# A change to a kernel

A Trainium2 kernel in raw Bass. Each change is traced through the code before it is run; then its result is given, and at the end why.

## The inputs

The reference program's inputs, by name, type and shape:

~~~text
L0_attn_hidden_states: float32 [2, 2048, 256]
L0_attn_wq: float32 [256, 1024]
L0_attn_wk: float32 [256, 1024]
L0_attn_wv: float32 [256, 1024]
L0_attn_wo: float32 [1024, 256]
L0_attn_rel_bias: float32 [32, 16]
L0_ffn_gate_w: float32 [8, 256]
L0_ffn_gate_b: float32 [8]
L0_ffn_expert_w: float32 [8, 256, 256]
L0_ffn_expert_b: float32 [8, 256]
~~~

## The kernel

This version passes the check below. Parts that the changes do not touch are left out, as marked.

~~~python
import numpy as np
import concourse.bass as bass
from concourse import mybir
from contextlib import ExitStack
B, S, D = 2, 2048, 256
H, DK = 16, 64
PAIRS = H // 2
NEG = -3.0e38
BUCKETS = 32
E = 8
KT = D // 128
TT = S // 128
QC = 512
CHUNKS = S // QC
QT = QC // 128
KC = S // 512
BAND = 3 * 128
EPS = 1e-5
M_UNIT = 256.0
STEPS = B * CHUNKS * TT
BAND_STEPS = [3, 5, 8, 10, 13, 15]
BUCKET_FROM = [0, 1, 2, 3, 4, 5, 6, 7, 8, 12, 16, 23, 32, 46, 64, 91]
M_ROW = 32
SEL = 11 + TT * TT // 4
ROWS = SEL + 128
W_UNIT = 64.0
def key_tiles(c):
    near = [j for j in range(QT * c - 1, QT * c + QT + 1) if 0 <= j < TT]
    order = [j for j in range(TT) if j not in near]
    for n, j in enumerate(near):
        order.insert(BAND_STEPS[n], j)
    return order
def band_span(c, j):
    lo, hi = max(128 * (j - 1), QC * c), min(128 * (j + 2), QC * (c + 1))
    return (lo - QC * c, hi - QC * c, lo - 128 * (j - 1)) if lo < hi else None
def mixed(i, kc):
    return -4 <= 4 * kc - i <= 1
def variant(c, j):
    return min(max(j - QT * c - 1, 0), 4)
PIECES = QT * KC
AHEAD = 5
LAST_PRE = TT - 1 - AHEAD
SUMS = TT - 1
YJ = QT // 2
RING = 8
SLOTS = B * CHUNKS
FILLS = 3 * 4
G_ALL = SLOTS * PAIRS
FF = E * KT
LN_STEPS = 2 * TT + 7
JOBS = {1: ("den", 0), 2: ("proj", 0), 4: ("proj", 1), 6: ("proj", 2), 8: ("inv", 0), 11: ("max", 0), 12: ("y", 0), 14: ("y", 1),
        15: ("proj", 3)}
INV_AT, REST_AT, HIGH_AT, LOW_AT = 4, 6, 9, 10
WO_AT = 15
INV_UNIT = 512.0
SQ = 16
def piece_of(u):
    return u // KC, u % KC
def jobs_of(g):
    out = []
    for s, (kind, n) in sorted(JOBS.items()):
        if kind == "proj":
            if g % CHUNKS == CHUNKS - 1:
                continue
            n += 4 * (g % CHUNKS)
        out.append((s, kind, n))
    return out
def shape_tables():
    rp = np.arange(-255, 256)
    bucket = np.array([max(n for n in range(16) if BUCKET_FROM[n] <= abs(r)) + 16 * (r > 0) for r in rp])
    hot = (np.arange(BUCKETS)[:, None] == bucket[None, :]).astype(np.float32)
    onehot = np.zeros((BUCKETS, 2, 512), np.float32)
    onehot[:, 0, :511] = hot[:, ::-1]
    onehot[:, 1, :511] = hot
    rows = np.zeros((128, ROWS), np.float32)
    r = np.arange(128) % 64
    for t in range(QT):
        rows[:, t] = (r < 2 * QT) & (r % QT == t)
    for n in range(5):
        rows[:, QT + n] = ((r < 2 * QT) & (r % QT < n)) + M_UNIT * (r == M_ROW)
    rows[:, 9] = r < QT
    rows[:, 10] = (QT <= r) & (r < 2 * QT)
    for i in range(TT):
        for kc in range(KC):
            rows[:, 11 + KC * i + kc] = 4 * kc - i >= 2
    for n in range(4):
        rows[n, SEL:] = (np.arange(128) // 64 == n % 2) / INV_UNIT
    return onehot, rows, np.eye(128, dtype=np.float32)
def layer(nc, x, w_pairs, wo, rel_bias, gate_wT, gate_b, expert_wT, expert_bT, onehot, rows, eye, out, w_scratch, t_scratch):
    f32, f16 = mybir.dt.float32, mybir.dt.float16
    ACT, ALU, AX = mybir.ActivationFunctionType, mybir.AluOpType, mybir.AxisListType
    ctx = ExitStack()
    with ctx:
        def sb(name, shape, dt):
            return ctx.enter_context(nc.sbuf_tensor(name, shape, dt))
        def pb(name, shape, dt):
            return ctx.enter_context(nc.psum_tensor(name, shape, dt))
        def sem(name):
            return ctx.enter_context(nc.semaphore(name))
# ... lines 100 to 103 left out
        ek = sb("ek", [128, 5, 128], f16)
        eq = sb("eq", [128, 2, QC], f16)
# ... lines 106 to 117 left out
        sel = sb("sel", [4, 128], f16)
# ... lines 119 to 128 left out
        mpart = sb("mpart", [128, CHUNKS, 2, QT, KC, 2], f32)
        msum = sb("msum", [128, 2 * QT, KC], f32)
        tick = sb("tick", [1, PIECES], f32)
        mcol = sb("mcol", [128, 2 * QT], f32)
        mrow = sb("mrow", [2 * QT, 128], f16)
        rowc = sb("rowc", [128, ROWS], f32)
        far = sb("far", [128, 6, H], f32)
        far16 = sb("far16", [128, H], f16)
        farv = sb("farv", [128, 2, H + 2], f32)
        rb = sb("rb", [BUCKETS, 3, H], f32)
        stats = sb("stats", [128, TT, 6], f32)
        mv = sb("mv", [128, TT, 2], f32)
        var = sb("var", [128, TT], f32)
        std = sb("std", [128, TT], f32)
        rstd = sb("rstd", [128, TT], f32)
        newton = sb("newton", [128, TT], f32)
        psums = sb("psums", [128, KT, TT // 4], f32)
        pooled = sb("pooled", [128, KT], f32)
        gwT = sb("gwT", [128, KT, E], f32)
# ... lines 148 to 150 left out
        qh, ql, kh, kl = [[qk[:, S * (2 * n + b):S * (2 * n + b + 1)] for b in range(B)] for n in range(4)]
# ... lines 152 to 160 left out
        st = pb("st", [128, 4, 512], f32)
# ... lines 162 to 167 left out
        set_v = sem("set_v")
# ... lines 169 to 189 left out
        far_set = sem("far_set")
# ... lines 191 to 195 left out
        m_in = sem("m_in")
        st_ready = sem("st_ready")
# ... lines 198 to 239 left out
        NBAND = sum(band_span(c, j) is not None for c in range(CHUNKS) for j in range(TT)) * B
        GROUPS = TT // 4
        def step_of(n):
            g, s = divmod(n % STEPS, TT)
            return g, s, key_tiles(g % CHUNKS)[s]
        def band_of(n):
            g, s, j = step_of(n)
            return band_span(g % CHUNKS, j)
        def sums_before(i, n):
            g, s = divmod(n, TT)
            return (i * SLOTS + g + 1) * SUMS + max(s, 1)
        def piece_at(s):
            return 1 + (s + AHEAD) // TT, (s + AHEAD) % TT
        @block.sync
        def _(sp):
# ... lines 255 to 257 left out
            sp.dma_start(hot, onehot).then_inc(consts_in, 16)
            sp.dma_start(rowc[:, :], rows).then_inc(consts_in, 16)
            sp.dma_start(rb[:, 0, :], rel_bias).then_inc(rel_in, 16)
            sp.dma_start(rb[:, 1, :], rel_bias[15:16, :].broadcast_to((BUCKETS, H))).then_inc(rel_in, 16)
            sp.dma_start(far[:, 0, :], rel_bias[31:32, :].broadcast_to((128, H))).then_inc(rel_in, 16)
            sp.dma_start(far[:, 1, :], rel_bias[15:16, :].broadcast_to((128, H))).then_inc(rel_in, 16)
            sp.dma_start(w3[:, :, :, :].rearrange("p n k c -> p (n k c)"), w_pairs[0, :, :]).then_inc(w_in, 16)
            sp.dma_start(gwT[:, :, :], gate_wT.rearrange("(k p) e -> p k e", p=128)).then_inc(consts_in, 16)
# ... lines 266 to 268 left out
            sp.dma_start(w_scratch, by_dist).then_inc(scratch_out, 16)
            sp.wait_ge(scratch_out, 16)
            for n in range(2):
                for to, heads in ((0, H), (H, 2)):
                    src = w_scratch[:, n, 127:127 + BAND]
                    src = bass.AP(src.tensor, src.offset, [[1024, heads], [-1, 128], [1, BAND]])
                    sp.dma_start(t_scratch[n, to:to + heads, :, :], src).then_inc(tables_out, 16)
            sp.wait_ge(tables_out, 64)
            sp.dma_start(t2f[:, :, :], t_scratch[1, 0:2, :, :].rearrange("h p u -> p h u")).then_inc(t2_in, 16)
            def max_in(G, g):
                sp.wait_ge(m_row, G + 1)
                for h in range(2):
                    sp.dma_start(eq[64 * h + M_ROW:64 * h + M_ROW + 1, g % 2, :].rearrange("p (t q) -> p t q", q=128),
                                 mrow[QT * h:QT * h + QT, :]).then_inc(m_in, 16)
            def inverse_in(G):
                sp.wait_ge(den_row, G + 1)
                for h in range(2):
                    sp.dma_start(den_c[32 * h:32 * h + 32, :], den_s[64 * h:64 * h + 1, :].rearrange("o (a b) -> o a b", b=SQ)).then_inc(den_in, 16)
                sp.wait_ge(inv_hi, G + 1)
                sp.wait_ge(inv_lo, G + 1)
                sp.wait_ge(inv_ready, G + 1)
                for n in range(2):
                    for h in range(2):
                        sp.dma_start(inv_r[2 * n + h:2 * n + h + 1, :].rearrange("o (a b) -> o a b", b=SQ),
                                     inv16[32 * h:32 * h + 32, n, :]).then_inc(inv_in, 16)
            max_in(0, 0)
            with sp.Fori(0, PAIRS) as i:
                sp.wait_ge(band_in, i * NBAND + 1)
                sp.dma_start(t1[:, :, :], t_scratch[0, bass.ds(2 * i, 2), :, :].rearrange("h p u -> p h u")).then_inc(t1_in, 16)
                sp.wait_ge(w_lo, i + 1)
                sp.wait_ge(w_hi, i + 1)
                sp.dma_start(w3[:, :, :, :].rearrange("p n k c -> p (n k c)"),
                             w_pairs[bass.ds(i + 1, 1), :, :].rearrange("a p n -> p (a n)")).then_inc(w_in, 16)
                sp.wait_ge(tab_set, 3 * i + 3)
                sp.dma_start(t2f[:, :, :], t_scratch[1, bass.ds(2 * i + 2, 2), :, :].rearrange("h p u -> p h u")).then_inc(t2_in, 16)
                sp.wait_ge(wo_lo, i + 1)
                sp.dma_start(wo_s[:, :], wo[bass.ds(i * 128, 128), :]).then_inc(wo_in, 16)
                for g in range(SLOTS):
                    inverse_in(i * SLOTS + g)
                    max_in(i * SLOTS + g + 1, (g + 1) % SLOTS)
            inverse_in(G_ALL)
            sp.wait_ge(y_ready, YJ * G_ALL + 1)
            sp.wait_ge(exp_done, STEPS * PAIRS + 4)
            sp.wait_ge(pv_done, STEPS * PAIRS + RING)
            sp.wait_ge(sum_p, (G_ALL + 1) * SUMS)
            sp.wait_ge(m_in, 32 * (G_ALL + 1))
            sp.wait_ge(lo_v, 8 * (B * PAIRS + 1))
            for b in range(B):
                sp.dma_start(xr[:, TT * b:TT * b + TT, :], x[b, :, :].rearrange("(t p) d -> p t d", p=128)).then_inc(xr_in[b], 16)
                if b == 0:
                    sp.dma_start(ewf, expert_wT.rearrange("(k p) n -> p k n", p=128)).then_inc(ew_in, 16)
            for b in range(B):
                sp.wait_ge(res, (2 * b + 2) * TT)
                sp.dma_start(out[b, :, :].rearrange("(t p) d -> p t d", p=128), xr[:, TT * b:TT * b + TT, :]).then_inc(out_done, 16)
            sp.wait_ge(out_done, 16 * B)
        @block.gpsimd
        def _(pool):
            nc.gpsimd.memset(ones[:, :], 1.0).then_inc(set_pool, 1)
            nc.gpsimd.memset(unit[:, :], 1.0 / INV_UNIT).then_inc(set_pool, 1)
            nc.gpsimd.memset(wo16[:, :, :], 0.0).then_inc(wo_lo, 1)
            pool.wait_ge(tr_ready, B * GROUPS)
            nc.gpsimd.memset(acc[1][:, :, :], 1.0).then_inc(sum_p, SUMS)
            def rest_of_inverse(G):
                pool.wait_ge(inv_hi, G + 1)
                nc.gpsimd.tensor_tensor(inv16[:, 1, :], inv_c[:, :], inv16[:, 0, :], ALU.subtract).then_inc(inv_lo, 1)
            with pool.Fori(0, PAIRS) as i:
                for n in range(STEPS):
                    g, s, _ = step_of(n)
                    G = i * SLOTS + g
                    if s == 0:
                        continue
                    pool.wait_ge(exp_done, i * STEPS + n + 3)
                    if s == 1:
                        pool.wait_ge(den_ready, G + 1)
                        a = prob[:, (n - 1) % RING, :, :]
                    else:
                        pool.wait_ge(sum_p, (G + 1) * SUMS + s - 1)
                        a = acc[g % 2][:, :, :]
                    nc.gpsimd.tensor_tensor(acc[g % 2][:, :, :], a, prob[:, n % RING, :, :], ALU.add).then_inc(sum_p, 1)
                    if s == REST_AT:
                        rest_of_inverse(G)
            rest_of_inverse(G_ALL)
        @block.tensor
        def _(pe):
            def transposes(k):
                for g in range(GROUPS):
                    n = k * GROUPS + g
                    pe.wait_ge(xn_ready, n + 1)
                    if n >= 2:
                        pe.wait_ge(xh_a, KT * (n - 1))
                        pe.wait_ge(xl_v, KT * (n - 1))
                    for a in range(KT):
                        for t in range(4):
                            last = nc.tensor.transpose(st[:, 2 * (g % 2) + a, 128 * t:128 * t + 128],
                                                       xn[g % 2][:, D * t + 128 * a:D * t + 128 * a + 128], ident[:, :])
                    last.then_inc(tr_ready, 1)
            def project(b, f, bank):
                if f < 8:
# ... lines 367 to 370 left out
                else:
                    for t in range(4):
                        at = S * b + 128 * (4 * (f - 8) + t)
                        terms = [(t_[:, k, at:at + 128], w[:, 2, k, :]) for k in range(KT) for w, t_ in ((wh, xh), (wl, xh), (wh, xl))]
                        for n, (t_, w) in enumerate(terms):
                            last = nc.tensor.matmul(bank[:, 128 * t:128 * t + 128], t_, w, start=(n == 0), stop=(n == len(terms) - 1))
                last.then_inc(fill, 1)
            def scores_wait(i, n):
                g, s, j = step_of(n)
                b, c = divmod(g, CHUNKS)
                G = i * SLOTS + n // TT
                if s == 0:
                    pe.wait_ge(m_in, (G + 1) * 32)
                    if g < 2:
                        pe.wait_ge(far_set, (i + n // STEPS) * 4 + 2 * g + 2)
                    if c == 0:
                        P = i * B + n // (CHUNKS * TT)
                        pe.wait_ge(lo_v, P * 8 + 8)
                pe.wait_ge(exp_done, i * STEPS + n + 1)
            def scores(n):
                g, s, j = step_of(n)
                b, c = divmod(g, CHUNKS)
                keys, queries = slice(128 * j, 128 * j + 128), slice(QC * c, QC * c + QC)
                terms = [(kh[b][:, keys], qh[b][:, queries]), (kh[b][:, keys], ql[b][:, queries]),
                         (kl[b][:, keys], qh[b][:, queries]), (ek[:, variant(c, j), :], eq[:, g % 2, :])]
                for r, (w, t) in enumerate(terms):
                    for h in range(2):
                        last = nc.tensor.matmul(st[:, 2 * (n % 2) + h, :], w[64 * h:64 * h + 64, :], t[64 * h:64 * h + 64, :],
                                                start=(r == 0), stop=(r == len(terms) - 1))
                last.then_inc(st_ready, 1)
            def piece(G, g, u):
                b, c = divmod(g, CHUNKS)
                t, kc = piece_of(u)
                pe.wait_ge(pre_used, 2 * (G * PIECES + u) + 2)
                at = 128 * (QT * c + t)
                for h in range(2):
                    last = nc.tensor.matmul(pre[:, h, :], qh[b][64 * h:64 * h + 64, at:at + 128],
                                            kh[b][64 * h:64 * h + 64, 512 * kc:512 * kc + 512], start=True, stop=True)
                last.then_inc(pre_ready, 1)
            def maxima(G):
                pe.wait_ge(m_col, G + 1)
                nc.tensor.transpose(pm[0:2 * QT, 0:128], mcol[:, :], ident[:, :]).then_inc(m_tr, 1)
            def values(i, n):
                g, s, j = step_of(n)
                pe.wait_ge(exp_done, i * STEPS + n + 3)
                if s == 0:
                    pe.wait_ge(o_out, i * SLOTS + g + 1)
                    if g % CHUNKS == 0:
                        pe.wait_ge(v_a, (i * B + g // CHUNKS) * 4 + 4)
                for h in range(2):
                    last = nc.tensor.matmul(po[64 * h:64 * h + 64, :], v[:, g // CHUNKS, j, 64 * h:64 * h + 64],
                                            prob[:, n % RING, h, :], start=(s == 0), stop=(s == TT - 1))
                last.then_inc(pv_done, 1)
            def denominators(G, g):
                pe.wait_ge(sum_p, (G + 1) * SUMS)
                for h in range(2):
                    last = nc.tensor.matmul(pm[64 * h:64 * h + 64, :], unit[:, :], acc[(g + 1) % 2][:, h, :], start=True, stop=True)
                last.then_inc(den_ready, 1)
            def inverses(G):
                pe.wait_ge(inv_in, 64 * (G + 1))
                nc.tensor.matmul(pm[:, :], sel[:, :], inv_r[:, :], start=True, stop=True).then_inc(inv_ready, 1)
            def output(G, t, loads):
                if t == 0:
                    pe.wait_ge(o_lo, G + 1)
                    if loads is not None:
                        pe.wait_ge(wo_lo, loads)
                for n in range(2):
                    at = 128 * (2 * t + n)
                    terms = [(o16[:, 0, at:at + 128], wo16[:, 0, :]), (o16[:, 0, at:at + 128], wo16[:, 1, :]),
                             (o16[:, 1, at:at + 128], wo16[:, 0, :])]
                    for r, (o, w) in enumerate(terms):
                        last = nc.tensor.matmul(pm[:, D * n:D * n + D], o, w, start=(r == 0), stop=(r == len(terms) - 1))
                last.then_inc(y_ready, 1)
            def bank_left(i, g, job):
                s, kind, n = job
                G = i * SLOTS + g
# ... lines 447 to 462 left out
            pe.wait_ge(consts_in, 16 * 6)
            pe.wait_ge(set_v, 1)
            for n in range(2):
                nc.tensor.matmul(pre[0:H, n, :], rb[:, 2, :], hot[:, n, :], start=True, stop=True).then_inc(dist_ready, 1)
            for b in range(B):
                transposes(b)
# ... lines 469 to 472 left out
            for f in range(FILLS):
                if f >= 4:
                    if f < 12:
                        pe.wait_ge(lo_v, min(f - 3, 8))
                project(0, f, st[:, f % 4, :])
            pe.wait_ge(dist_out, 2)
            pe.wait_ge(hi_a, 8)
            for u in range(PIECES):
                piece(0, 0, u)
            maxima(0)
            pe.wait_ge(v_a, 4)
            for n in range(2):
                scores_wait(0, n)
                scores(n)
            for u in range(AHEAD):
                piece(1, 1, u)
            pe.wait_ge(set_pool, 2)
            pe.wait_ge(set_v, 14)
            with pe.Fori(0, PAIRS) as i:
                before = (SLOTS - 1, jobs_of(SLOTS - 1)[-1])
                def next_piece(n):
                    g, s, _ = step_of(n)
                    ahead, u = piece_at(s)
                    to = g + ahead
                    if u == 0 and to % CHUNKS == 0:
                        pe.wait_ge(hi_a, (i * B + g // CHUNKS + 1) * 8 + 8)
                    piece(i * SLOTS + to, to % SLOTS, u)
                def jobs(n, before):
                    g, s, _ = step_of(n)
                    G = i * SLOTS + g
                    for at, kind, k in jobs_of(g):
                        if at != s:
                            continue
                        if before[0] > g:
                            bank_left(i - 1, *before) if before[1][1] != "max" else pe.wait_ge(m_row, G + 1)
                        else:
                            bank_left(i, *before)
                        before = (g, (at, kind, k))
                        if kind == "proj":
                            if k == 0 and g == CHUNKS:
                                pe.wait_ge(w_hi, i + 2)
                                pe.wait_ge(w_lo, i + 2)
                            project(1 - g // CHUNKS, k, pm[:, :])
                        elif kind == "den":
                            denominators(G, g)
                        elif kind == "inv":
                            inverses(G)
                        elif kind == "y":
                            output(G, k, (i + 1) if g == 0 else (i + 2))
                        else:
                            maxima(G + 1)
                    return before
                for n in range(0, STEPS, 2):
                    next_piece(n)
                    for m in (n + 2, n + 3):
                        scores_wait(i, m)
                        scores(m)
                    next_piece(n + 1)
                    before = jobs(n, before)
                    values(i, n)
                    values(i, n + 1)
                    before = jobs(n + 1, before)
            pe.wait_ge(y_add, G_ALL * YJ + 1)
            denominators(G_ALL, 0)
            pe.wait_ge(den_row, G_ALL + 1)
            inverses(G_ALL)
            pe.wait_ge(o_lo, G_ALL + 1)
            for t in range(YJ):
                if t:
                    pe.wait_ge(y_add, G_ALL * YJ + t + 1)
                output(G_ALL, t, None)
            pe.wait_ge(y_add, (G_ALL + 1) * YJ + 1)
            def back(b, t):
                n = b * CHUNKS + t
                pe.wait_ge(ff_acc, (n + 1) * FF)
                if n:
                    pe.wait_ge(ft_out, n)
                for a in range(4):
                    for k in range(KT):
                        last = nc.tensor.transpose(pre[:, a // 2, D * (a % 2) + 128 * k:D * (a % 2) + 128 * k + 128],
                                                   accf[t % 2][:, k, 128 * a:128 * a + 128], ident[:, :])
                last.then_inc(ft_ready, 1)
            for b in range(B):
                if b:
# ... lines 557 to 559 left out
                for k in range(KT):
                    last = nc.tensor.matmul(pm[0:1, 0:E], pooled[:, k:k + 1], gwT[:, k, :], start=(k == 0), stop=(k == KT - 1))
                last.then_inc(g_log, 1)
                pe.wait_ge(gv, b * 11 + 11)
                nc.tensor.matmul(pm[:, 0:E], ones[0:1, :], g1[0:1, 7, :], start=True, stop=True).then_inc(g_bc, 1)
                pe.wait_ge(ew_hi, 1)
                pe.wait_ge(ew_lo, 1)
                pe.wait_ge(xh_a, (B + b + 1) * KT * GROUPS)
                pe.wait_ge(xl_v, (B + b + 1) * KT * GROUPS)
                for t in range(CHUNKS):
                    for m in range(FF):
# ... lines 571 to 576 left out
                        for r, (w, a) in enumerate(terms):
                            last = nc.tensor.matmul(st[:, n % 4, :], w, a, start=(r == 0), stop=(r == len(terms) - 1))
                        last.then_inc(ff_ready, 1)
                    if t:
                        back(b, t - 1)
                back(b, CHUNKS - 1)
        @block.scalar
        def _(act):
            def ln_sqrt(k):
                act.wait_ge(ln_add, k + 1)
                nc.scalar.activation(std[:, :], var[:, :], ACT.Sqrt).then_inc(ln_sq, 1)
            def high_tokens(k):
                for g in range(GROUPS):
                    act.wait_ge(tr_ready, k * GROUPS + g + 1)
                    for a in range(KT):
                        at = S * (k % B) + 512 * g
                        act.activation(xh[:, a, at:at + 512], st[:, 2 * (g % 2) + a, :], ACT.Copy,
                                       accum_out=psums[:, a, g:g + 1]).then_inc(xh_a, 1)
            def split_weights(k):
                act.wait_ge(w_in, 16 * (k + 1))
                nc.scalar.activation(wh[:, :, :, :], w3[:, :, :, :], ACT.Copy, scale=W_UNIT).then_inc(w_hi, 1)
            def high(b, f, bank, P):
                act.wait_ge(fill, P * FILLS + f + 1)
                if f < 8:
                    t = f % 4
                    dst = (qh if f < 4 else kh)[b][:, QC * t:QC * t + QC]
                    nc.scalar.activation(dst, bank, ACT.Copy, scale=1.0 / W_UNIT).then_inc(hi_a, 1)
                else:
                    nc.scalar.activation(v[:, b, 4 * (f - 8):4 * (f - 8) + 4, :].rearrange("p t d -> p (t d)"), bank,
                                         ACT.Copy, scale=1.0 / W_UNIT).then_inc(v_a, 1)
            def max_row(G):
                act.wait_ge(m_tr, G + 1)
                nc.scalar.activation(mrow[:, :], pm[0:2 * QT, 0:128], ACT.Copy, scale=-1.0 / M_UNIT).then_inc(m_row, 1)
            def probs(i, n, bands):
                g, s, _ = step_of(n)
                if band_of(n):
                    bands += 1
                    act.wait_ge(band_in, i * NBAND + bands + 1)
                else:
                    act.wait_ge(st_ready, i * STEPS + n + 1)
                act.wait_ge(pv_done, i * STEPS + n + 1)
                was = n - RING
                act.wait_ge(sum_p, sums_before(i, was))
                nc.scalar.activation(prob[:, n % RING, :, :], st[:, 2 * (n % 2):2 * (n % 2) + 2, :], ACT.Exp).then_inc(exp_done, 1)
                return bands
            def out_of_psum(i, g):
                act.wait_ge(pv_done, i * STEPS + (g + 1) * TT + RING)
                act.wait_ge(o_norm, i * SLOTS + g + 1)
                nc.scalar.activation(o_raw[:, :], po[:, :], ACT.Copy).then_inc(o_out, 1)
            def sums_of_psum(G):
                act.wait_ge(den_ready, G + 2)
                act.wait_ge(inv_ready, G + 1)
                nc.scalar.activation(den_s[:, :], pm[:, :], ACT.Copy).then_inc(den_row, 1)
            def high_inverse(G):
                act.wait_ge(den_inv, G + 1)
                act.wait_ge(inv_ready, G + 1)
                nc.scalar.activation(inv16[:, 0, :], inv_c[:, :], ACT.Copy).then_inc(inv_hi, 1)
            def high_output(G):
                act.wait_ge(o_norm, G + 1)
                act.wait_ge(y_ready, G * YJ + 1)
                nc.scalar.activation(o16[:, 0, :], pm[:, :], ACT.Copy).then_inc(o_hi, 1)
            def split_wo(k):
                act.wait_ge(wo_in, 16 * (k + 1))
                act.wait_ge(y_ready, (k * SLOTS + 1) * YJ + 1)
                nc.scalar.activation(wo16[:, 0, :], wo_s[:, :], ACT.Copy, scale=W_UNIT).then_inc(wo_hi, 1)
            act.wait_ge(dist_ready, 2)
# ... lines 643 to 655 left out
            with act.Fori(0, PAIRS) as i:
                bands = 0
                def rest(n):
                    g, s, _ = step_of(n)
                    G = i * SLOTS + g
# ... lines 661 to 705 left out
        def _(dve):
            def statistics(k, src, b):
                base = k * LN_STEPS
                for t in range(TT):
                    nc.vector.bn_stats(stats[:, t, :], src[:, TT * b + t, :]).then_inc(lnv, 1)
                dve.wait_ge(lnv, base + TT)
                for t in range(TT):
                    nc.vector.bn_aggr(mv[:, t, :], stats[:, t, :]).then_inc(lnv, 1)
                dve.wait_ge(lnv, base + 2 * TT)
                nc.vector.tensor_scalar(var[:, :], mv[:, :, 1], EPS, None, ALU.add).then_inc(ln_add, 1)
                dve.wait_ge(ln_sq, k + 1)
                nc.vector.reciprocal(rstd[:, :], std[:, :]).then_inc(lnv, 1)
                dve.wait_ge(lnv, base + 2 * TT + 1)
                nc.vector.tensor_tensor(newton[:, :], rstd[:, :], rstd[:, :], ALU.mult).then_inc(lnv, 1)
                dve.wait_ge(lnv, base + 2 * TT + 2)
                nc.vector.tensor_tensor(newton[:, :], newton[:, :], var[:, :], ALU.mult).then_inc(lnv, 1)
                dve.wait_ge(lnv, base + 2 * TT + 3)
                nc.vector.tensor_scalar(newton[:, :], newton[:, :], -0.5, 1.5, ALU.mult, ALU.add).then_inc(lnv, 1)
                dve.wait_ge(lnv, base + 2 * TT + 4)
                nc.vector.tensor_tensor(rstd[:, :], rstd[:, :], newton[:, :], ALU.mult).then_inc(lnv, 1)
                dve.wait_ge(lnv, base + 2 * TT + 5)
            def low_tokens(k, g):
                for a in range(KT):
                    n = (k * GROUPS + g) * KT + a
                    at = S * (k % B) + 512 * g
                    dve.wait_ge(xh_a, n + 1)
                    nc.vector.tensor_tensor(xl[:, a, at:at + 512], st[:, 2 * (g % 2) + a, :], xh[:, a, at:at + 512],
                                            ALU.subtract).then_inc(xl_v, 1)
            def normalise(k, ln, src, b):
                for g in range(GROUPS):
                    if k * GROUPS + g >= 2:
                        dve.wait_ge(tr_ready, k * GROUPS + g - 1)
                    for t in range(4):
                        a = 4 * g + t
                        last = nc.vector.tensor_scalar(xn[g % 2][:, D * t:D * t + D], src[:, TT * b + a, :], mv[:, a, 0:1],
                                                       rstd[:, a:a + 1], ALU.subtract, ALU.mult)
                    last.then_inc(xn_ready, 1)
                    if g:
                        low_tokens(k, g - 1)
                low_tokens(k, GROUPS - 1)
                dve.wait_ge(xn_ready, (k + 1) * GROUPS)
                nc.vector.memset(g1[0:1, 6, 0:1], 0.0).then_inc(lnv, 1)
                dve.wait_ge(lnv, ln * LN_STEPS + 2 * TT + 6)
                nc.vector.memset(g1[0:1, 6, 1:2], 0.0).then_inc(lnv, 1)
            def residual(ln, r, b):
                for t in range(TT):
                    a = TT * b + t
                    last = nc.vector.tensor_scalar(y[:, a, :], y[:, a, :], mv[:, t, 0:1], rstd[:, t:t + 1], ALU.subtract, ALU.mult)
                last.then_inc(lnv, 1)
                dve.wait_ge(lnv, ln * LN_STEPS + 2 * TT + 6)
                dve.wait_ge(xr_in[b], 16)
                for t in range(TT):
                    a = TT * b + t
                    nc.vector.tensor_tensor(xr[:, a, :], xr[:, a, :], y[:, a, :], ALU.add).then_inc(res, 1)
                dve.wait_ge(res, r * TT + TT)
                nc.vector.memset(g1[0:1, 6, 1:2], 0.0).then_inc(lnv, 1)
            def low_weights(k):
                dve.wait_ge(w_hi, k + 1)
                nc.vector.scalar_tensor_tensor(wl[:, :, :, :], w3[:, :, :, :], W_UNIT, wh[:, :, :, :],
                                               ALU.mult, ALU.subtract).then_inc(w_lo, 1)
            def far_rows(pair, buf):
                for h in range(2):
                    nc.vector.tensor_scalar(eq[64 * h:64 * h + 32, buf, :].rearrange("p (t q) -> p t q", q=128),
                                            rowc[64 * h:64 * h + 32, 0:QT].unsqueeze(2).broadcast_to((32, QT, 128)),
                                            farv[64 * h:64 * h + 32, 0, bass.ds(2 * pair + h, 1)], None, ALU.mult).then_inc(far_set, 1)
            def pair_table(pair, k):
                dve.wait_ge(t2_in, 16 * (k + 1))
                nc.vector.tensor_copy(tab[:, :, 3:6, :], t2f[:, :, :].rearrange("p h (n u) -> p h n u", u=128)).then_inc(tab_set, 1)
                for h in range(2):
                    one = farv[:, 1, bass.ds(2 * pair + h, 1)]
                    nc.vector.tensor_scalar(tab[:, h, 6:9, :].rearrange("p n u -> p (n u)"), ones[:, 0:1].broadcast_to((128, BAND)),
                                            one, None, ALU.mult).then_inc(tab_set, 1)
                    nc.vector.tensor_scalar(mpart[:, :, h, :, :, 1].rearrange("p c t k -> p c (t k)"),
                                            rowc[:, 11:SEL].rearrange("p (c n) -> p c n", c=CHUNKS), one, None, ALU.mult).then_inc(far_add, 1)
            def low(b, f, bank, P):
                t = f % 4
                dve.wait_ge(hi_a, P * 8 + f + 1)
                hi = (qh if f < 4 else kh)[b][:, QC * t:QC * t + QC]
                lo = (ql if f < 4 else kl)[b][:, QC * t:QC * t + QC]
                nc.vector.scalar_tensor_tensor(lo, bank, 1.0 / W_UNIT, hi, ALU.mult, ALU.subtract).then_inc(lo_v, 1)
            def piece_max(G, g, u, first=False):
                c = g % CHUNKS
# ... lines 788 to 793 left out
                if near:
                    nc.vector.memset(tick[0:1, u:u + 1], 0.0)
                    for h in range(2):
                        nc.vector.tensor_tensor_reduce(pre[:, h, :], pre[:, h, :], tab[:, h, at:at + 4, :].rearrange("p n u -> p (n u)"),
                                                       1.0, NEG, ALU.add, ALU.max, mpart[:, c, h, t, kc:kc + 1, 0]).then_inc(pre_used, 1)
                else:
                    nc.vector.reduce_max(mpart[:, c, :, t, kc, 0], pre[:, :, :], AX.X).then_inc(pre_used, 2)
# ... lines 801 to 805 left out
            def band(i, n, bands):
                span = band_of(n)
                if not span:
                    return bands
                lo, hi, at = span
                dve.wait_ge(st_ready, i * STEPS + n + 1)
                if bands == 0:
                    dve.wait_ge(t1_in, 16 * (i + 1))
                o = st[:, 2 * (n % 2):2 * (n % 2) + 2, lo:hi]
                nc.vector.tensor_tensor(o, o, t1[:, :, at:at + hi - lo], ALU.add).then_inc(band_in, 1)
                return bands + 1
            def invert(G):
                dve.wait_ge(den_in, 32 * (G + 1))
                nc.vector.reciprocal(inv_c[:, :], den_c[:, :]).then_inc(den_inv, 1)
            def normalise_output(G):
                dve.wait_ge(inv_ready, G + 2)
                dve.wait_ge(o_out, G + 1)
                nc.vector.tensor_tensor(pm[:, :], o_raw[:, :], pm[:, :], ALU.mult).then_inc(o_norm, 1)
            def low_output(G):
                dve.wait_ge(o_hi, G + 1)
                nc.vector.tensor_tensor(o16[:, 1, :], pm[:, :], o16[:, 0, :], ALU.subtract).then_inc(o_lo, 1)
            def low_wo(k):
                dve.wait_ge(wo_hi, k + 1)
                nc.vector.scalar_tensor_tensor(wo16[:, 1, :], wo_s[:, :], W_UNIT, wo16[:, 0, :], ALU.mult, ALU.subtract).then_inc(wo_lo, 1)
            def add_output(G, g, t):
                at = ((g - 1) % SLOTS) * QT + 2 * t
                dve.wait_ge(y_ready, G * YJ + t + 2)
                dve.wait_ge(y_zero, 1)
                to = y[:, at:at + 2, :].rearrange("p a d -> p (a d)")
                nc.vector.scalar_tensor_tensor(to, pm[:, :], 1.0 / W_UNIT, to, ALU.mult, ALU.add).then_inc(y_add, 1)
            dve.wait_ge(rel_in, 64)
            dve.wait_ge(consts_in, 16 * 6)
            nc.vector.tensor_tensor(rb[:, 2, :], rb[:, 0, :], rb[:, 1, :], ALU.subtract).then_inc(set_v, 1)
            nc.vector.tensor_tensor(far[:, 2, :], far[:, 0, :], far[:, 1, :], ALU.subtract).then_inc(set_v, 1)
            dve.wait_ge(set_v, 2)
            nc.vector.tensor_copy(far16[:, :], far[:, 2, :]).then_inc(set_v, 1)
            dve.wait_ge(set_v, 3)
            nc.vector.tensor_copy(far[:, 3, :], far16[:, :]).then_inc(set_v, 1)
            dve.wait_ge(set_v, 4)
            nc.vector.tensor_tensor(far[:, 4, :], far[:, 2, :], far[:, 3, :], ALU.subtract).then_inc(set_v, 1)
            dve.wait_ge(set_v, 5)
            nc.vector.tensor_scalar(far[:, 5, :], far[:, 3, :], rowc[:, 9:10], None, ALU.mult).then_inc(set_v, 1)
            dve.wait_ge(set_v, 6)
            for to, heads in ((0, H), (H, 2)):
                nc.vector.scalar_tensor_tensor(farv[:, 0, to:to + heads], far[:, 4, 0:heads], rowc[:, 10:11],
                                               far[:, 5, 0:heads], ALU.mult, ALU.add).then_inc(set_v, 1)
                nc.vector.tensor_copy(farv[:, 1, to:to + heads], far[:, 2, 0:heads]).then_inc(set_v, 1)
            nc.vector.tensor_copy(ek[:, :, :], rowc[:, QT:QT + 5].unsqueeze(2).broadcast_to((128, 5, 128))).then_inc(set_v, 1)
            nc.vector.memset(eq[:, :, :], 0.0).then_inc(set_v, 1)
            nc.vector.tensor_copy(sel[:, :], rowc[0:4, SEL:ROWS]).then_inc(set_v, 1)
            nc.vector.memset(tab[:, :, 0:3, :], 0.0).then_inc(set_v, 1)
            low_weights(0)
            for b in range(B):
                dve.wait_ge(x_in[b], 16)
                statistics(b, y, b)
                normalise(b, b, y, b)
            dve.wait_ge(set_v, 14)
            dve.wait_ge(set_pool, 1)
            far_rows(0, 0)
            pair_table(0, 0)
            for f in range(8):
                low(0, f, st[:, f % 4, :], 0)
            dve.wait_ge(lnv, B * LN_STEPS)
            nc.vector.memset(y[:, :, :], 0.0).then_inc(y_zero, 1)
            dve.wait_ge(y_zero, 1)
            nc.vector.memset(o_raw[:, :], 0.0).then_inc(o_out, 1)
# ... lines 872 to 880 left out
            with dve.Fori(0, PAIRS) as i:
                bands = 0
                def next_maximum(n):
                    g, s, _ = step_of(n)
                    G = i * SLOTS + g
                    ahead, u = piece_at(s)
                    if u == 0 and g == SLOTS - 2:
                        dve.wait_ge(m_col, G + 2)
                        pair_table(i + 1, i + 1)
                        dve.wait_ge(tab_set, 3 * i + 6)
                        dve.wait_ge(far_add, 2 * i + 4)
                    piece_max(G + ahead, (g + ahead) % SLOTS, u)
                def rest(n):
                    g, s, _ = step_of(n)
                    G = i * SLOTS + g
                    if s == 4 and g == 0:
                        dve.wait_ge(st_ready, i * STEPS + 2)
                        far_rows(i, 1)
                    if s == 4 and g == SLOTS - 1:
                        dve.wait_ge(st_ready, i * STEPS + (SLOTS - 1) * TT)
                        far_rows(i + 1, 0)
                    if s == 0 and g == CHUNKS - 1:
# ... lines 903 to 930 left out
            dve.wait_ge(ew_hi, 1)
            nc.vector.scalar_tensor_tensor(ewl, ewf, W_UNIT, ewh, ALU.mult, ALU.subtract).then_inc(ew_lo, 1)
            dve.wait_ge(y_add, (G_ALL + 1) * YJ + 1)
            for b in range(B):
                statistics(B + 3 * b, y, b)
# ... lines 936 to 941 left out
                dve.wait_ge(g_log, b + 1)
                nc.vector.scalar_tensor_tensor(g1[0:1, 1, :], pm[0:1, 0:E], 1.0 / S, g1[0:1, 0, :], ALU.mult, ALU.add).then_inc(gv, 1)
                dve.wait_ge(gv, b * 11 + 3)
                nc.vector.tensor_copy(g1[0:1, 3, :], g1[0:1, 1, :]).then_inc(gv, 1)
                nc.vector.max(g1[0:1, 2, :], g1[0:1, 1, :]).then_inc(gv, 1)
                dve.wait_ge(gv, b * 11 + 5)
                nc.vector.tensor_scalar(g1[0:1, 4, 0:1], g1[0:1, 2, 0:1], -1.0, None, ALU.mult).then_inc(gv, 1)
                nc.vector.tensor_scalar(g1[0:1, 3, :], g1[0:1, 1, :], g1[0:1, 2, 1:2], None, ALU.is_ge).then_inc(gv, 1)
                dve.wait_ge(gv, b * 11 + 7)
                dve.wait_ge(g_exp, b + 1)
                nc.vector.tensor_tensor(g1[0:1, 5, :], g1[0:1, 5, :], g1[0:1, 3, :], ALU.mult).then_inc(gv, 1)
                dve.wait_ge(gv, b * 11 + 8)
                nc.vector.reduce_sum(g1[0:1, 4, 1:2], g1[0:1, 5, :], AX.X).then_inc(gv, 1)
                dve.wait_ge(gv, b * 11 + 9)
                nc.vector.reciprocal(g1[0:1, 4, 2:3], g1[0:1, 4, 1:2]).then_inc(gv, 1)
                dve.wait_ge(gv, b * 11 + 10)
                nc.vector.tensor_scalar(g1[0:1, 7, :], g1[0:1, 5, :], g1[0:1, 4, 2:3], None, ALU.mult).then_inc(gv, 1)
                dve.wait_ge(g_bc, b + 1)
                nc.vector.tensor_copy(gate[:, :], pm[:, 0:E]).then_inc(gate_set, 1)
                dve.wait_ge(gate_set, b + 1)
                def ft_copy(t):
                    dve.wait_ge(ft_ready, b * CHUNKS + t + 1)
                    nc.vector.tensor_copy(y[:, TT * b + 4 * t:TT * b + 4 * t + 4, :].rearrange("p a d -> p (a d)"),
                                          pre[:, :, :].rearrange("p a n -> p (a n)")).then_inc(ft_out, 1)
# ... lines 966 to 983 left out
def kernel(L0_attn_hidden_states, L0_attn_wq, L0_attn_wk, L0_attn_wv, L0_attn_wo, L0_attn_rel_bias,
# ... lines 985 to 988 left out
    onehot, rows, eye = shape_tables()
# ... lines 990 to 1000 left out
    aps = [nc.dram_tensor(n, a.shape, mybir.dt.from_np(a.dtype), kind="ExternalInput").ap() for n, a in arrays.items()]
    out = nc.dram_tensor("out", (B, S, D), mybir.dt.float32, kind="ExternalOutput").ap()
    tables = nc.dram_tensor("t_scratch", (2, H + 2, 128, BAND), mybir.dt.float32, kind="Internal").ap()
    scratch = nc.dram_tensor("w_scratch", (H, 2, 512), mybir.dt.float32, kind="Internal").ap()
# ... lines 1005 to 1008 left out
~~~

## The check

Each version is built for the chip and then run in the instruction-level simulator with its race detector on. The run must end, and the outputs must be finite and agree with the reference within bounds. A version can fail by a data race, a semaphore race, a deadlock, NaN or inf, wrong values, a read of memory that it has not written, or a refusal by the build. The simulator fills memory that was never written with NaN and refuses most reads of bytes that still belong to an earlier tile. The race detector takes semaphore waits and drains, with what follows from them, as order. Queue order serves between TensorE's matmuls and transposes, except in the row-tile case below; on another engine it does not order a compute instruction's write after an earlier compute instruction's read, whatever the distance. It also counts as data races, when nothing orders them, two engines on one PSUM bank and 32-partition quadrant, reads included; two matmuls from different row tiles of one tiling mode into one bank and quadrant; and two Pool instructions in which different Q7 cores both read or both write the same 16 partitions, the cores being counted from each operand's start partition. A wait on an engine's compute instruction covers its earlier compute instructions. Most reads of SBUF or PSUM bytes last written under another tensor's name are refused, padding included.

## Change 1, to the kernel above

~~~diff
--- before.py
+++ after.py
@@ -14,15 +14,16 @@
 CHUNKS = S // QC
 QT = QC // 128
 KC = S // 512
+M_ROW = 2 * QT
 BAND = 3 * 128
 EPS = 1e-5
 M_UNIT = 256.0
 STEPS = B * CHUNKS * TT
 BAND_STEPS = [3, 5, 8, 10, 13, 15]
 BUCKET_FROM = [0, 1, 2, 3, 4, 5, 6, 7, 8, 12, 16, 23, 32, 46, 64, 91]
-M_ROW = 32
 SEL = 11 + TT * TT // 4
-ROWS = SEL + 128
+ODD = SEL + 128 + 1
+ROWS = ODD + 1
 W_UNIT = 64.0
 def key_tiles(c):
     near = [j for j in range(QT * c - 1, QT * c + QT + 1) if 0 <= j < TT]
@@ -73,18 +74,20 @@
     onehot[:, 0, :511] = hot[:, ::-1]
     onehot[:, 1, :511] = hot
     rows = np.zeros((128, ROWS), np.float32)
-    r = np.arange(128) % 64
+    r = np.arange(128) % 32
     for t in range(QT):
         rows[:, t] = (r < 2 * QT) & (r % QT == t)
     for n in range(5):
         rows[:, QT + n] = ((r < 2 * QT) & (r % QT < n)) + M_UNIT * (r == M_ROW)
     rows[:, 9] = r < QT
     rows[:, 10] = (QT <= r) & (r < 2 * QT)
+    for h in range(2):
+        rows[:, ODD - 1 + h] = np.arange(128) // 32 % 2 == h
     for i in range(TT):
         for kc in range(KC):
             rows[:, 11 + KC * i + kc] = 4 * kc - i >= 2
     for n in range(4):
-        rows[n, SEL:] = (np.arange(128) // 64 == n % 2) / INV_UNIT
+        rows[n, SEL:SEL + 128] = (np.arange(128) // 64 == n % 2) / INV_UNIT
     return onehot, rows, np.eye(128, dtype=np.float32)
 def layer(nc, x, w_pairs, wo, rel_bias, gate_wT, gate_b, expert_wT, expert_bT, onehot, rows, eye, out, w_scratch, t_scratch):
     f32, f16 = mybir.dt.float32, mybir.dt.float16
@@ -135,6 +138,7 @@
         far = sb("far", [128, 6, H], f32)
         far16 = sb("far16", [128, H], f16)
         farv = sb("farv", [128, 2, H + 2], f32)
+        fpair = sb("fpair", [128, 2, PAIRS + 1], f32)
         rb = sb("rb", [BUCKETS, 3, H], f32)
         stats = sb("stats", [128, TT, 6], f32)
         mv = sb("mv", [128, TT, 2], f32)
@@ -275,10 +279,12 @@
                     sp.dma_start(t_scratch[n, to:to + heads, :, :], src).then_inc(tables_out, 16)
             sp.wait_ge(tables_out, 64)
             sp.dma_start(t2f[:, :, :], t_scratch[1, 0:2, :, :].rearrange("h p u -> p h u")).then_inc(t2_in, 16)
-            def max_in(G, g):
+            def max_in(G, g, far):
                 sp.wait_ge(m_row, G + 1)
-                for h in range(2):
-                    sp.dma_start(eq[64 * h + M_ROW:64 * h + M_ROW + 1, g % 2, :].rearrange("p (t q) -> p t q", q=128),
+                sp.wait_ge(far_set, far)
+                for k in range(4):
+                    h = k % 2
+                    sp.dma_start(eq[32 * k + M_ROW:32 * k + M_ROW + 1, g % 2, :].rearrange("p (t q) -> p t q", q=128),
                                  mrow[QT * h:QT * h + QT, :]).then_inc(m_in, 16)
             def inverse_in(G):
                 sp.wait_ge(den_row, G + 1)
@@ -291,7 +297,7 @@
                     for h in range(2):
                         sp.dma_start(inv_r[2 * n + h:2 * n + h + 1, :].rearrange("o (a b) -> o a b", b=SQ),
                                      inv16[32 * h:32 * h + 32, n, :]).then_inc(inv_in, 16)
-            max_in(0, 0)
+            max_in(0, 0, 1)
             with sp.Fori(0, PAIRS) as i:
                 sp.wait_ge(band_in, i * NBAND + 1)
                 sp.dma_start(t1[:, :, :], t_scratch[0, bass.ds(2 * i, 2), :, :].rearrange("h p u -> p h u")).then_inc(t1_in, 16)
@@ -305,13 +311,13 @@
                 sp.dma_start(wo_s[:, :], wo[bass.ds(i * 128, 128), :]).then_inc(wo_in, 16)
                 for g in range(SLOTS):
                     inverse_in(i * SLOTS + g)
-                    max_in(i * SLOTS + g + 1, (g + 1) % SLOTS)
+                    max_in(i * SLOTS + g + 1, (g + 1) % SLOTS, 2 * i + (3 if g == SLOTS - 1 else 2))
             inverse_in(G_ALL)
             sp.wait_ge(y_ready, YJ * G_ALL + 1)
             sp.wait_ge(exp_done, STEPS * PAIRS + 4)
             sp.wait_ge(pv_done, STEPS * PAIRS + RING)
             sp.wait_ge(sum_p, (G_ALL + 1) * SUMS)
-            sp.wait_ge(m_in, 32 * (G_ALL + 1))
+            sp.wait_ge(m_in, 64 * (G_ALL + 1))
             sp.wait_ge(lo_v, 8 * (B * PAIRS + 1))
             for b in range(B):
                 sp.dma_start(xr[:, TT * b:TT * b + TT, :], x[b, :, :].rearrange("(t p) d -> p t d", p=128)).then_inc(xr_in[b], 16)
@@ -380,23 +386,32 @@
                 b, c = divmod(g, CHUNKS)
                 G = i * SLOTS + n // TT
                 if s == 0:
-                    pe.wait_ge(m_in, (G + 1) * 32)
-                    if g < 2:
-                        pe.wait_ge(far_set, (i + n // STEPS) * 4 + 2 * g + 2)
+                    pe.wait_ge(m_in, (G + 1) * 64)
                     if c == 0:
                         P = i * B + n // (CHUNKS * TT)
                         pe.wait_ge(lo_v, P * 8 + 8)
                 pe.wait_ge(exp_done, i * STEPS + n + 1)
-            def scores(n):
-                g, s, j = step_of(n)
-                b, c = divmod(g, CHUNKS)
-                keys, queries = slice(128 * j, 128 * j + 128), slice(QC * c, QC * c + QC)
-                terms = [(kh[b][:, keys], qh[b][:, queries]), (kh[b][:, keys], ql[b][:, queries]),
-                         (kl[b][:, keys], qh[b][:, queries]), (ek[:, variant(c, j), :], eq[:, g % 2, :])]
-                for r, (w, t) in enumerate(terms):
-                    for h in range(2):
-                        last = nc.tensor.matmul(st[:, 2 * (n % 2) + h, :], w[64 * h:64 * h + 64, :], t[64 * h:64 * h + 64, :],
-                                                start=(r == 0), stop=(r == len(terms) - 1))
+            def scores(i, n):
+                for m in (n, n + 1):
+                    g, s, j = step_of(m)
+                    b, c = divmod(g, CHUNKS)
+                    scores_wait(i, m)
+                    keys, queries = slice(128 * j, 128 * j + 128), slice(QC * c, QC * c + QC)
+                    if m > n:
+                        for d in range(2):
+                            near = step_of(n + d)[2]
+                            for h in range(2):
+                                k = 2 * d + h
+                                last = nc.tensor.matmul(st[:, k, :], ek[32 * k:32 * k + 32, variant(c, near), :],
+                                                        eq[32 * k:32 * k + 32, g % 2, :], start=(d == 1), stop=(d == 0))
+                            if d == 0:
+                                last.then_inc(st_ready, 1)
+                    terms = [(kh[b][:, keys], qh[b][:, queries]), (kh[b][:, keys], ql[b][:, queries]),
+                             (kl[b][:, keys], qh[b][:, queries])]
+                    for r, (w, t) in enumerate(terms):
+                        for h in range(2):
+                            last = nc.tensor.matmul(st[:, 2 * (m % 2) + h, :], w[64 * h:64 * h + 64, :], t[64 * h:64 * h + 64, :],
+                                                    start=(m == n and r == 0), stop=(m > n and r == len(terms) - 1))
                 last.then_inc(st_ready, 1)
             def piece(G, g, u):
                 b, c = divmod(g, CHUNKS)
@@ -481,13 +496,11 @@
                 piece(0, 0, u)
             maxima(0)
             pe.wait_ge(v_a, 4)
-            for n in range(2):
-                scores_wait(0, n)
-                scores(n)
+            scores(0, 0)
             for u in range(AHEAD):
                 piece(1, 1, u)
             pe.wait_ge(set_pool, 2)
-            pe.wait_ge(set_v, 14)
+            pe.wait_ge(set_v, 16)
             with pe.Fori(0, PAIRS) as i:
                 before = (SLOTS - 1, jobs_of(SLOTS - 1)[-1])
                 def next_piece(n):
@@ -524,9 +537,7 @@
                     return before
                 for n in range(0, STEPS, 2):
                     next_piece(n)
-                    for m in (n + 2, n + 3):
-                        scores_wait(i, m)
-                        scores(m)
+                    scores(i, n + 2)
                     next_piece(n + 1)
                     before = jobs(n, before)
                     values(i, n)
@@ -764,10 +775,9 @@
                 nc.vector.scalar_tensor_tensor(wl[:, :, :, :], w3[:, :, :, :], W_UNIT, wh[:, :, :, :],
                                                ALU.mult, ALU.subtract).then_inc(w_lo, 1)
             def far_rows(pair, buf):
-                for h in range(2):
-                    nc.vector.tensor_scalar(eq[64 * h:64 * h + 32, buf, :].rearrange("p (t q) -> p t q", q=128),
-                                            rowc[64 * h:64 * h + 32, 0:QT].unsqueeze(2).broadcast_to((32, QT, 128)),
-                                            farv[64 * h:64 * h + 32, 0, bass.ds(2 * pair + h, 1)], None, ALU.mult).then_inc(far_set, 1)
+                nc.vector.tensor_scalar(eq[:, buf, :].rearrange("p (t q) -> p t q", q=128),
+                                        rowc[:, 0:QT].unsqueeze(2).broadcast_to((128, QT, 128)),
+                                        fpair[:, 1, bass.ds(pair, 1)], None, ALU.mult).then_inc(far_set, 1)
             def pair_table(pair, k):
                 dve.wait_ge(t2_in, 16 * (k + 1))
                 nc.vector.tensor_copy(tab[:, :, 3:6, :], t2f[:, :, :].rearrange("p h (n u) -> p h n u", u=128)).then_inc(tab_set, 1)
@@ -850,16 +860,21 @@
                 nc.vector.scalar_tensor_tensor(farv[:, 0, to:to + heads], far[:, 4, 0:heads], rowc[:, 10:11],
                                                far[:, 5, 0:heads], ALU.mult, ALU.add).then_inc(set_v, 1)
                 nc.vector.tensor_copy(farv[:, 1, to:to + heads], far[:, 2, 0:heads]).then_inc(set_v, 1)
+            nc.vector.tensor_scalar(fpair[:, 0, :], farv[:, 0, :].rearrange("p (n h) -> p n h", h=2)[:, :, 1], rowc[:, ODD:ODD + 1], None,
+                                    ALU.mult).then_inc(set_v, 1)
+            dve.wait_ge(set_v, 11)
+            nc.vector.scalar_tensor_tensor(fpair[:, 1, :], farv[:, 0, :].rearrange("p (n h) -> p n h", h=2)[:, :, 0], rowc[:, ODD - 1:ODD],
+                                           fpair[:, 0, :], ALU.mult, ALU.add).then_inc(set_v, 1)
             nc.vector.tensor_copy(ek[:, :, :], rowc[:, QT:QT + 5].unsqueeze(2).broadcast_to((128, 5, 128))).then_inc(set_v, 1)
             nc.vector.memset(eq[:, :, :], 0.0).then_inc(set_v, 1)
-            nc.vector.tensor_copy(sel[:, :], rowc[0:4, SEL:ROWS]).then_inc(set_v, 1)
+            nc.vector.tensor_copy(sel[:, :], rowc[0:4, SEL:SEL + 128]).then_inc(set_v, 1)
             nc.vector.memset(tab[:, :, 0:3, :], 0.0).then_inc(set_v, 1)
             low_weights(0)
             for b in range(B):
                 dve.wait_ge(x_in[b], 16)
                 statistics(b, y, b)
                 normalise(b, b, y, b)
-            dve.wait_ge(set_v, 14)
+            dve.wait_ge(set_v, 16)
             dve.wait_ge(set_pool, 1)
             far_rows(0, 0)
             pair_table(0, 0)
~~~

### Trace

1. The hunks, in order.
- Constants: `M_ROW` goes from 32 to 2*QT = 8. `ODD` = SEL + 129 and `ROWS` = SEL + 130.
- Host table: rows repeat every 32 partitions, two parity masks are added, and the selector gets an upper bound.
- SBUF: new `fpair` [128, 2, 9] f32.
- SP: `max_in` gains a `far_set` wait and four DMAs into `eq`. The final `m_in` wait becomes 64 per group.
- PE: `scores_wait` drops `far_set`. `scores` handles a pair of steps, with four 32-row matmuls for the `ek`/`eq` term over `st` banks 0 to 3. The callers change and the `set_v` wait becomes 16.
- DVE: `far_rows` becomes one instruction over 128 partitions. Two instructions build `fpair`, and `set_v` counts 16.

2. Table layout. SEL = 11 + 64 = 75, so ODD = 204, ROWS = 205, and the masks sit in columns 203 and 204. The selector fills 75 to 202, and both `rows[n, SEL:SEL + 128]` and the `sel` copy take exactly those 128 columns. In each block of 32, r 0..7 carry the far rows, r = 8 carries 256 in `ek`, and r 9..31 are zero. Mask 203 is 1 on blocks 0 and 2, and mask 204 on blocks 1 and 3. Growth per partition is 8 + 72 bytes, which is negligible.

3. Values of the extra term. `fpair[:, 0, n]` = odd head times mask 204, and `fpair[:, 1, n]` = even head times mask 203 plus that. Block k therefore holds head k % 2. `scores` uses k = 2d + h, so block k feeds head h and bank `st[:, k, :]`. `max_in` puts `mrow[QT*h...]` with h = k % 2 in partition 32k + 8. The largest index is `far_rows(8, 0)`, reading column 8 of 9. The arithmetic is consistent.

4. Does `far_rows` now wipe a maximum row? It writes all 128 partitions of one `eq` buffer, row 8 included, with 0 there.
- In trip i, group 0, `far_rows(i, 1)` makes `far_set` 2i + 2. `max_in` for group 1 waits 2i + 2, so the maximum lands after it.
- In group 7, `far_rows(i + 1, 0)` makes 2i + 3, and `max_in` for the next group 0 waits 2i + 3.
- First trip: `max_in(0, 0, 1)` waits 1. Last trip: i = 7, g = 7 waits 17, and 1 + 16 = 17 increments exist.
- The middle groups wait 2i + 2, and their buffers already have their far rows.

The order is closed by `sp.wait_ge(far_set, far)`.

5. Does `far_rows` overwrite bytes still being read? For buffer 1 it waits `st_ready` at i*STEPS + 2, after every score matmul of the previous group 7. For buffer 0 in group 7 it waits i*STEPS + 112, which is the last step of group 6. That count now comes at the end of a pair, after all reads of the buffer. The earlier DMA writes were awaited by PE before those matmuls, so they are ordered too.

6. Removed `far_set` waits on PE. PE waits `m_in` at 64(G + 1). Those four DMAs are issued after SP saw `far_set`, so the DVE write precedes the PE read. Counts: 4 × 16 = 64 per group, and 65 groups give 4160, which is the final wait. `max_in(G + 1)` needs `m_row` from `maxima(G + 1)`, which PE issues after its wait for group G. Increments of two groups therefore do not mix at a wait, and `mrow` is not rewritten under a DMA that reads it.

7. The paired scores, steps 0 and 1. Step 0 writes three 64-row terms into banks 0 and 1, with start on r = 0. After the wait for step 1, blocks 0 and 1 add the extra term with stop, and `st_ready` becomes 1. Blocks 2 and 3 open banks 2 and 3 with start. Then step 1 adds three terms with start false and stop on the last, and `st_ready` becomes 2. Each bank gets one start, before everything else.

Deadlock? The pair (n + 2, n + 3) waits for the exponentials of n and n + 1 before releasing `st_ready` for n + 2. Both already have their `st_ready` from the previous pair, and their `pv_done` and `sum_p` waits reach eight steps back. No cycle appears in the printed lines.

8. Row tiles. The four 32-row matmuls go to four different banks. In bank 1 a 64-row matmul at partitions 64..127 is followed by a 32-row one at 32..63. In bank 2 a 32-row matmul at 64..95 is followed by a 64-row one at 0..63. These are different tiling modes. The stated conflict is for different row tiles of one mode, so that clause does not fire. The Trainium skill on PSUM likewise states the collision of two TensorE writes for row tiles of one tiling mode. Some doubt remains for the general exception "across row tiles", but nothing here is a certain fault.

9. The DVE setup, counted. `set_v` 1 and 2 are the differences, 3 is `far16`, 4 is `far[:, 3]`, 5 is `far[:, 4]` and 6 is `far[:, 5]`. After `dve.wait_ge(set_v, 6)` the loop over `(0, H), (H, 2)` issues:
- 7: writes `farv[:, 0, 0:16]`
- 8: writes `farv[:, 1, 0:16]`
- 9: writes `farv[:, 0, 16:18]`
- 10: writes `farv[:, 1, 16:18]`

The next instruction is new: `nc.vector.tensor_scalar(fpair[:, 0, :], farv[:, 0, :].rearrange(...)[:, :, 1], rowc[:, ODD:ODD + 1], ...)`, increment 11. It reads columns 1, 3, ..., 17 of `farv[:, 0, :]`, which writes 7 and 9 produce. Which wait stands between them? The last one is still `set_v` 6, which covers only up to `far[:, 5]`. The new `dve.wait_ge(set_v, 11)` stands after the reader, not before it.

10. Does something else order that read? No DRAIN instruction is issued, and no other semaphore is waited on between increment 7 and this read. The Trainium skill on VectorE says that the per-op DRAIN does not make a same-engine read-after-write safe, and that AWS's compiler treats one as needing a semaphore. It also says one intervening DVE op removed the stale read as measured. Here one op (increment 10) lies between write 9 and the read, so silicon might give the right value. The check, however, takes waits and drains as order, and grants queue order between TensorE's matmuls and transposes, not between these Vector compute instructions. The read of `farv` against writes 7 and 9 is therefore unordered. The other printed dependent steps of this setup have their wait, such as `dve.wait_ge(set_v, 5)` before `far[:, 5]`.

11. The second `fpair` instruction reads `farv` and `fpair[:, 0, :]` behind the wait for 11, which also covers 7 to 10, so it is sound. `ek`, the `eq` memset, `sel` and the `tab` memset are 13 to 16. The 16 in both waits is right, and `far_rows(0, 0)` follows it. Operands are legal: [P, 1] fp32 scalars, all in SBUF and all starting at partition 0.

12. Weighing. The paired scores, the `eq` protocol and the counts close. One open place is met early and on every schedule: the first `fpair` instruction reads `farv` with only `set_v` 6 awaited. The forecast is a data race on `farv` on the Vector engine. What speaks for a pass is a detector that tolerates a read some instructions behind its write. The change of tiling mode within a bank is a second, weaker risk of the same kind.

Verdict before the run: it fails with a data race (chance of passing: 14 in 100).

### Result

The version failed with a data race.

~~~text
RaceCondition: Single-core race (core 0)
READ(farv) without proper synchronization with prior op WRITE(farv) which is DVE instruction #7, but this READ is only synchronized with DVE instructions through #6.
Prior Instruction I-8240 : DVE TensorScalarPtr wait:S[set_v]>=6 out=[dt.float32@farv_set:[[36, 128], [1, 16]]] in=[dt.float32@far_set+64:[[96, 128], [1, 16]], dt.float32@rowc_set+10:[[205, 128], [1, 1]], dt.float32@far_set+80:[[96, 128], [1, 16]]] op0=AluOpType.mult reverse0=False op1=AluOpType.add reverse1=False apply_transpose=False is_tensor_scalar_addr=False is_scalar_tensor_tensor=True is_tensor_tensor_scan=False negate_second_output=False  update:S[set_v]++1
Current Instruction I-8244 : DVE TensorScalarPtr out=[dt.float32@fpair_set:[[18, 128], [1, 9]]] in=[dt.float32@farv_set+1:[[36, 128], [2, 9]], dt.float32@rowc_set+204:[[205, 128], [1, 1]]] op0=AluOpType.mult reverse0=False op1=AluOpType.bypass reverse1=False apply_transpose=False is_tensor_scalar_addr=False is_scalar_tensor_tensor=False is_tensor_tensor_scan=False negate_second_output=False  update:S[set_v]++1
~~~

## Trying a fix

Steps 9 and 10 found it: the READ is the first `fpair` instruction, I-8244. The prior WRITE, I-8240, is DVE instruction #7, into `farv[:, 0, 0:16]`; `set_v` 6 is all that is awaited. A wait for 10 covers both head ranges.

~~~diff
--- before.py
+++ after.py
@@ -861,4 +861,5 @@
                                                far[:, 5, 0:heads], ALU.mult, ALU.add).then_inc(set_v, 1)
                 nc.vector.tensor_copy(farv[:, 1, to:to + heads], far[:, 2, 0:heads]).then_inc(set_v, 1)
+            dve.wait_ge(set_v, 10)
             nc.vector.tensor_scalar(fpair[:, 0, :], farv[:, 0, :].rearrange("p (n h) -> p n h", h=2)[:, :, 1], rowc[:, ODD:ODD + 1], None,
                                     ALU.mult).then_inc(set_v, 1)
~~~

Increments 7 to 10 precede the new wait in the queue, so it cannot block, and the read then follows every `farv` write. No count changes; `set_v` still ends at 16. The remaining risk is a fault hidden so far: 64-row and 32-row matmuls accumulate into one `st` bank, and the detector may object across row tiles. The tiling modes differ and the `eq` protocol closes, so a pass is more likely. Chance of passing: 77 in 100.

The patched version passed the check.

The pass confirms that the read of `farv` was the only fault the check met; the patched version was not run on a chip. The patch cures the fault by real order before the reader. A wait for 9 would already cover writes 7 and 9, so the 10 gives up only the freedom to start before the copy counted 10 has ended. No other printed setup read needs mending.

## Why change 1 failed

The rule comes from the check: waits and drains, with what follows from them, order this access, and queue order, which serves between TensorE's matmuls and transposes except in the row-tile case, does not order these two Vector compute instructions. Before the change the printed readers of `farv`, in `far_rows` and `pair_table`, stood behind `dve.wait_ge(set_v, 14)`, which covered its writes.

For a chip the matter is unclear. The Trainium skill on VectorE calls a same-engine read-after-write unsafe without a semaphore, yet it measured that one intervening DVE op removes the stale read. Three ops lie between write 7 and the read, and one between write 9 and the read.

The trace in hindsight. The forecast of the trace was right. Step 9 decided it by counting `set_v` and finding the wait for 11 behind the reader; step 10 added the rule. The 17 `far_set` increments and the 4160 for `m_in` follow from the code. The patched version keeps the paired scores and the wait `sp.wait_ge(far_set, far)` of step 4 and passes, so both are settled for this check. The doubt of step 8, which step 12 ranks second, is thereby settled for the check and not for a chip. Steps 4 and 5 also depend on the DVE's `rest`, whose printed part is incomplete.

To carry over. When an instruction on an engine other than TensorE is inserted that reads an earlier result of the same engine, count the semaphore up to the last producer and look for a wait of at least that value, a drain, or another wait from which the producer's completion follows, between the producer and the reader; a wait placed after the reader protects only the instructions that follow that wait.
